# A change to a kernel

A Trainium2 kernel in raw Bass. Each change is traced through the code before it is run; then its result is given, and at the end why.

## The inputs

The reference program's inputs, by name, type and shape:

~~~text
x: float32 [8, 512, 256]
cond_256: float32 [8, 64]
L0_cond_q_right: float32 [4, 64]
L0_cond_spectral_gate: float32 [1, 1, 1, 64]
L0_ffn_W_in: float32 [256, 256]
L0_ffn_b_in: float32 [256]
L0_ffn_W_gate: float32 [256, 8]
L0_ffn_b_gate: float32 [8]
L0_ffn_W1: float32 [8, 256, 1024]
L0_ffn_b1: float32 [8, 1024]
L0_ffn_W2: float32 [8, 1024, 256]
L0_ffn_b2: float32 [8, 256]
L0_ffn_W_out: float32 [256, 256]
L0_ffn_b_out: float32 [256]
~~~

## The kernel

This version passes the check below. Parts that the changes do not touch are left out, as marked.

~~~python
import concourse.bass as bass
from concourse import mybir
from contextlib import ExitStack
def moe_program(nc, x, cond, q_right, gate, W_in, b_in, W_gate, b_gate, W1, b1, W2, b2, W_out, b_out, out):
    f32, f16, bf16, i32 = mybir.dt.float32, mybir.dt.float16, mybir.dt.bfloat16, mybir.dt.int32
    ALU, ACT, AX = mybir.AluOpType, mybir.ActivationFunctionType, mybir.AxisListType
    P = 128
    N, D = x.shape
    E, _, F = W1.shape
    KD, KF = D // P, F // P
    NT = N // P
    K = 2
    TS = 256
    H = TS // P
    NBIG = -((E * (TS - 1) - K * N) // TS)
    NUNIT = (K * N + E * (P - 1)) // P - NBIG * H
    NSTEP = NBIG + NUNIT
    NTILE = NBIG + (NUNIT + H - 1) // H
    NA = NBIG * H + NUNIT
    BROWS = NBIG * TS
    CH = D // 4
    NCOND = cond.shape[0]
    XG = 4
    NG = NT // XG
    NP = NT // 2
    LG = 2
# ... lines 27 to 32 stand in the diff
        def sb(name, shape, dt):
            return ctx.enter_context(nc.sbuf_tensor(name, shape, dt))
        def sem(name):
            return ctx.enter_context(nc.semaphore(name))
        bank = [ctx.enter_context(nc.psum_tensor(f"bank{i}", [P, 512], f32)) for i in range(8)]
        FB = [bank[i] for i in (0, 1, 6, 7)]
        XB = [bank[i] for i in (2, 3)]
# ... lines 40 to 43 left out
        ZB = [bank[i] for i in (0, 1, 4, 6, 5)]
        NZ = len(ZB)
        w1s = sb("w1s", [P, E, 2, KD, F], f16)
        w2s = sb("w2s", [P, E, 2, KF, D], f16)
        ident = sb("ident", [P, P], f32)
        ident16 = sb("ident16", [P, P], f16)
        ones = sb("ones", [P, P], f32)
        ones16 = sb("ones16", [P, P], f16)
        ones3 = sb("ones3", [3, P], bf16)
        before = sb("before", [P, P], f16)
        mask = sb("mask", [P, CH], f32)
        iota_row = sb("iota_row", [P, P], f32)
        iota_e = sb("iota_e", [P, E], f32)
        first_row = sb("first_row", [1, NSTEP], f32)
# ... lines 58 to 67 stand in the diff
        bgr = sb("bgr", [1, E], f32)
        b2b = sb("b2b", [P, E, D], f32)
        boutb = sb("boutb", [P, D], f32)
        wout = sb("wout", [P, KD, D], f32)
# ... lines 72 to 79 left out
        bT = sb("bT", [P, E * KF + KD], f32)
        bg = sb("bg", [P, E], f32)
        front1 = w1s[:, 1:E].bitcast(f32).rearrange("p e l k f -> p (e l k f)")
        front2 = w2s[:, 1:E].bitcast(f32).rearrange("p e l k f -> p (e l k f)")
        def cut1(at, n, pattern, **sizes):
            return front1[:, at:at + n].rearrange(pattern, **sizes)
        def cut2(at, n, pattern, **sizes):
# ... lines 87 to 93 stand in the diff
        b3f = front1[0:3, 12544:12544 + 3 * D].rearrange("p (q d) -> p q d", q=3)
        b3r = front1[0:3, 13312:13312 + 3 * D // 2].bitcast(bf16).rearrange("p (q d) -> p q d", q=3)
        bin3 = front1[0:3, 13696:13696 + D].bitcast(bf16)
        xt_sb = cut2(0, NT * D, "p (i t k c) -> p i t k c", t=2, k=KD, c=P)
        xt_t = cut2(0, NT * D, "p (t k c) -> p t k c", k=KD, c=P)
        lgt = cut2(12256, LG * 4 * P, "p (g c) -> p g c", g=LG)
        TE = NT * E
        lg, dl, ex, pr, t3 = (cut2(8192 + i * TE, TE, "p (t e) -> p t e", t=NT) for i in range(5))
        oh = cut2(9472, K * TE, "p (k t e) -> p k t e", k=K, t=NT)
# ... lines 103 to 109 stand in the diff
        small = sb("small", [P, 6, E], f32)
# ... lines 111 to 117 stand in the diff
        slot16 = sb("slot16", [P, 2, K, NT], f16)
        ptmp = sb("ptmp", [P, NA], f32)
        dmap = sb("dmap", [P, NA], f32)
        dst = sb("dst", [P, NA], i32)
        src = sb("src", [P, 2, NA], i32)
        tile_e = sb("tile_e", [1, NSTEP], i32)
        te = front2[0:1, 8192:8192 + 2 * NSTEP * E].rearrange("p (s a e) -> p s a e", s=2, a=NSTEP)
# ... lines 125 to 140 left out
        hf = sb("hf", [P, 1 + E], f32)
        hbr = sb("hbr", [P, 3, E], f32)
        h12 = sb("h12", [P, E, 2], f32)
        kk = sb("kk", [P, 6, E], f32)
# ... lines 145 to 155 stand in the diff
        MU = (2 * KF + 2 * KD) * TS
# ... lines 157 to 162 stand in the diff
        bpc = region[0:3, RR:RR + 2 * D].rearrange("p (s d) -> p s d", s=2)
        raw2 = region[:, RR + RAW:RR + 2 * RAW].rearrange("p (k d) -> p k d", k=KF)
        w1u = region[:, RR:RR + 2 * RAW].bitcast(f16).rearrange("p (s l k f) -> p s l k f", s=2, l=2, k=KD)
        ohb = region[:, 0:K * P * NT // 2].bitcast(f16).rearrange("p (k b c q) -> p k b c q", k=K, c=P, q=2)
        oha = region[:, 4096:4096 + K * NA * NT // 2].bitcast(f16).rearrange("p (k b c q) -> p k b c q", k=K, c=NA, q=2)
        CT = 2
        NS = NT // CT
        SF = CT * K * D
# ... lines 171 to 173 left out
        def pairs(i):
            at = fin1[:, i * SF:(i + 1) * SF] if i < NF1 else fin2[:, (i - NF1) * SF:(i - NF1 + 1) * SF]
            return at.rearrange("p (t k d) -> p t k d", t=CT, k=K)
# ... lines 177 to 179 left out
        XC = NT // 4
        xres = [region[:, (KF + 2 * KD) * TS:MU],
                w1s[:, 0].bitcast(f32).rearrange("p l k f -> p (l k f)"),
                w2s[:, 0].bitcast(f32).rearrange("p l k f -> p (l k f)"),
                region[:, RR + RAW:RR + 2 * RAW]]
        def residual(i):
            c, q = divmod(i, XC // CT)
            return xres[c][:, q * CT * D:(q + 1) * CT * D].rearrange("p (t d) -> p t d", t=CT)
# ... lines 188 to 191 left out
        s_w1, s_w2 = sem("w1_loaded"), sem("w2_loaded")
# ... lines 193 to 231 left out
        s_wsq = sem("weff_squared")
        s_sx = sem("z_scale_ready")
        s_zlo = sem("z_split")
        s_ho = sem("exponents_ready")
# ... lines 236 to 241 stand in the diff
        s_r0h, s_r0l = sem("first_rows_high"), sem("first_rows_low")
        s_mp = sem("mid_product")
        s_mf = sem("mid_relu")
        s_mh, s_mq = sem("mid_high"), sem("mid_split")
# ... lines 246 to 259 left out
        TH = NT // 2
        x_h, out_h, z_h = (a.rearrange("(h p t) d -> h p t d", h=2, p=P) for a in (x, out, zbuf))
        y_h = ybuf[0:K * N, :].rearrange("(h p t k) d -> h p t k d", h=2, p=P, k=K)
        def tokens(a, t, n):
            return a[t // TH][:, t % TH:t % TH + n]
        def quarter(j, i):
            if i < 2:
                return raw1[:, i, :], w1s[:, j, 0, i, :], w1s[:, j, 1, i, :], s12[:, j, 0:1].bitcast(f32)
            k = slice((i - 2) * KF // 2, (i - 1) * KF // 2)
            return tuple(a.rearrange("p k d -> p (k d)") for a in (raw2[:, k], w2s[:, j, 0, k], w2s[:, j, 1, k])
                         ) + (s12[:, j, 1:2].bitcast(f32),)
        def later(i, n):
            return not isinstance(i, int) or i >= n
        GT = (NBIG - 1) // E
# ... lines 274 to 277 left out
        def first_step(a):
            return a if a < NBIG else NBIG + (a - NBIG) * H
        def halves(a):
            return H if a < NTILE - 1 else NA - (NTILE - 1) * H
        def last_step(a):
            return first_step(a) + (0 if a < NBIG else halves(a) - 1)
        def place(v):
# ... lines 285 to 290 stand in the diff
            return mids[:, v % 2, l, b, :] if v < NBIG else midu[:, v % 2, l, b, :]
        def tiles(eng, step):
            for a in range(GT + 1):
                step(a, a % 2, 0, a - 1, (a + 2) // 2)
# ... lines 295 to 298 left out
            for a in range((E - 1) * GT + 1, NBIG):
# ... lines 300 to 303 left out
        def load_channels(eng, half):
            rows = slice(half * CH, (half + 1) * CH)
            with nc.allow_non_contiguous_dma(reason="a few hundred words, one per channel"):
                eng.dma_start(qsrc[rows, 4:4 + NCOND], cond.rearrange("c q -> q c")).then_inc(s_q, 16)
                eng.dma_start(qsrc[rows, 0:4], q_right.rearrange("c q -> q c")).then_inc(s_q, 16)
        def load_gate(eng, half):
            rows = slice(half * CH, (half + 1) * CH)
            with nc.allow_non_contiguous_dma(reason="one word per channel"):
                eng.dma_start(qsrc[rows, 4 + NCOND:5 + NCOND], gate.rearrange("c q -> q c")).then_inc(s_gt, 16)
        @block.sync
        def _(sp):
            load_channels(sp, 0)
            sp.dma_start(winr[:], W_in.rearrange("(k p) n -> p k n", p=P)).then_inc(s_win, 16)
            for g in range(NG):
                sp.dma_start(xin[:, g * XG:(g + 1) * XG], tokens(x_h, g * XG, XG)).then_inc(s_x[g], 16)
            sp.dma_start(wout[:], W_out.rearrange("(k p) n -> p k n", p=P)).then_inc(s_late, 16)
            sp.dma_start(boutb[:], b_out.partition_broadcast(P)).then_inc(s_late, 16)
            def load_w1(j):
# ... lines 322 to 328 stand in the diff
                    sp.wait_ge(s_wl, 4 * j)
# ... lines 330 to 335 stand in the diff
                if q == 2:
                    sp.wait_ge(s_yp, NBIG + H)
                if q == NS // 2 - 2:
                    sp.wait_ge(s_mp, 4 * (NSTEP - 1))
                for i in range(2 * q, 2 * q + 2):
# ... lines 341 to 347 stand in the diff
            sp.wait_ge(s_ord, 1)
            load_w1(0)
            load_w2(0)
            for i in range(2, NP):
                store_z(i)
            sp.wait_ge(s_f[H - 1], 16)
# ... lines 354 to 359 stand in the diff
                if a < NBIG and phase(a) == 2 and j < E:
                    load_w2(j)
                if NBIG + 1 <= a < NBIG + NS // 2 - 1:
                    load_residual(a - NBIG - 1)
            for q in range(NS // 2 - 2, NS // 2):
                load_residual(q)
            for p in range(2):
                sp.wait_ge(s_sc[p], sum(16 * halves(a) for a in range(p, NTILE, 2)))
            for i in range(2):
                sp.dma_start(pairs(i)[:, 0:1], tokens(y_h, i * CT, 1)).then_inc(s_y0[i], 16)
            for i in range(2, NS):
                sp.dma_start(pairs(i), tokens(y_h, i * CT, CT)).then_inc(s_yi[i], 16)
            sp.wait_ge(s_o, NS - 1)
            sp.dma_start(tokens(out_h, (NS - 2) * CT, CT), residual(NS - 2)).then_inc(s_st2, 16)
            for t in range(CT):
                sp.wait_ge(s_o, NS + t)
                sp.dma_start(tokens(out_h, (NS - 1) * CT + t, 1), residual(NS - 1)[:, t:t + 1]
                             ).then_inc(s_st2, 16)
            sp.wait_ge(s_st2, 16 * 3)
            sp.wait_ge(s_st, 16 * (NS - 2))
        @block.gpsimd
        def _(pool):
# ... lines 382 to 399 left out
            g.tensor_copy(ident16[:], ident[:])
# ... lines 401 to 406 left out
            g.iota(first_row[:, 0:NBIG], [[TS, NBIG]], base=0, channel_multiplier=0,
                   allow_small_or_imprecise_dtypes=True)
            g.iota(first_row[:, NBIG:NSTEP], [[P, NUNIT]], base=0, channel_multiplier=0,
                   allow_small_or_imprecise_dtypes=True)
            g.iota(t16[:], [[0, 2], [1, NT // 2]], base=1, channel_multiplier=NT // 2, allow_small_or_imprecise_dtypes=True)
            g.iota(iota16[:], [[1, P], [0, 2]], base=0, channel_multiplier=0, allow_small_or_imprecise_dtypes=True)
            g.iota(widx[:], [[1, K], [K * N // 2, 2]], base=0, channel_multiplier=0,
                   allow_small_or_imprecise_dtypes=True)
            g.iota(pad_row[:], [[P, NA]], base=K * N + 2, channel_multiplier=1,
                   allow_small_or_imprecise_dtypes=True)
            link(g.memset(scan_keep[:], 1.0))
            g.memset(scan_keep[:, :, 0:1], 0.0).then_inc(s_const, 1)
# ... lines 419 to 427 left out
            g.tensor_copy(bin3[:, 0:D], bpc[:, 0, :])
            g.tensor_copy(bin3[:, D:2 * D], bpc[:, 0, :]).then_inc(s_b3, 1)
            def table(j):
# ... lines 431 to 444 left out
                g.tensor_tensor(b1p[:, j, :], bT[:, 0:E * KF].rearrange("p (e c) -> p e c", e=E)[
                    :, bass.ds(e, 1), :].rearrange("p e c -> p (e c)"),
                    cbits[:, 2, 1, j:j + 1].bitcast(f32).to_broadcast([P, KF]), ALU.mult).then_inc(s_tab, 1)
            def gather(a):
                for h in range(halves(a)):
                    at = src[:, 1, a * H + h:a * H + h + 1]
                    g.indirect_dma_start(out=gx[:, a % 2, h, :], out_offset=None, in_=zbuf,
                                         in_offset=bass.IndirectOffsetOnAxis(ap=at, axis=0)
                                         ).then_inc(s_g[a % 2] if a else s_f[h], 16)
            def scatter(a):
                for h in range(halves(a)):
                    pool.wait_ge(s_ys, first_step(a) + 1 + (h if a >= NBIG else 0))
                    at = dst[:, a * H + h:a * H + h + 1]
                    g.indirect_dma_start(out=ybuf, out_offset=bass.IndirectOffsetOnAxis(ap=at, axis=0),
# ... lines 459 to 463 left out
            pool.wait_ge(s_ho, 1)
            table(0)
            for a in range(NTILE):
                if a + 2 < NTILE:
# ... lines 468 to 474 stand in the diff
                if a:
                    scatter(a - 1)
            scatter(NTILE - 1)
            for i in range(NS - 2):
                pool.wait_ge(s_o, i + 1)
                pool.dma_start(tokens(out_h, i * CT, CT), residual(i)).then_inc(s_st, 16)
        @block.scalar
        def _(act):
            s = nc.scalar
            load_channels(act, 1)
            act.dma_start(brow[0:E * KF, :], b1.rearrange("e (c p) -> (e c) p", p=P)).then_inc(s_brow, 16)
            act.dma_start(brow[E * KF:E * KF + KD, :], b_in.rearrange("(k p) -> k p", p=P)).then_inc(s_brow, 16)
# ... lines 487 to 494 left out
            def copy_xt(i):
                act.wait_ge(s_xtp, i + 1)
                s.activation(xt_sb[:, i].rearrange("p t k c -> p (t k c)"), TB[i % 2][:], ACT.Copy
                             ).then_inc(s_xt, 1)
            def exp(g):
                act.wait_ge(s_ml, g + 1)
                t = slice(g * LT, (g + 1) * LT)
# ... lines 502 to 508 stand in the diff
                s.activation(w1s[:, j, 0].rearrange("p k f -> p (k f)"), raw1.rearrange("p k f -> p (k f)"),
                             ACT.Square, accum_out=wss[:, 0:1]).then_inc(s_sq1, 1)
            def w2_squares(j):
                act.wait_ge(s_w2, 32 * (j + 1))
                s.activation(w2s[:, j, 0].rearrange("p k f -> p (k f)"), raw2.rearrange("p k f -> p (k f)"),
                             ACT.Square, accum_out=wss[:, 1:2]).then_inc(s_sq2, 1)
            def piece(j, i):
                act.wait_ge(s_s, j + 1)
                raw, high, _, scale = quarter(j, i)
                s.activation(high, raw, ACT.Copy, scale=scale).then_inc(s_wh, 1)
            def copy_logits(g):
                act.wait_ge(s_lgp, g + 1)
                s.activation(lgt[:, g], LB[g][:], ACT.Copy).then_inc(s_lgc, 1)
# ... lines 522 to 524 left out
            for i in range(NP // 2, NP):
# ... lines 526 to 528 left out
                if i == 9:
                    act.wait_ge(s_we, 1)
                    s.activation(zj[:], weff.rearrange("p k d -> p (k d)"), ACT.Square,
# ... lines 532 to 542 left out
            for i in range(4):
                piece(0, i)
            act.wait_ge(s_te, 1)
            act.wait_ge(s_ho, 1)
            act.wait_ge(s_r0p, 1)
# ... lines 548 to 554 stand in the diff
                s.activation(xsr[:, a % 2, :, rows],
                             XB[v % 2][:].bitcast(f16)[:, 0:2 * KD * n].rearrange("p (m t) -> p m t", m=2 * KD),
                             ACT.Copy).then_inc(s_xc, 1)
            def step(v):
                r = act.value_load(tile_e[0:1, v:v + 1], min_val=0, max_val=E - 1)
                n, j = cols(v), rank_of(v)
                if v < NBIG and (v == 0 or phase(v) == 0 and rank_of(v) > 0):
                    act.wait_ge(s_tab, j + 1)
                for b in range(4):
                    act.wait_ge(s_mp, v * 4 + (b + 1))
                    if v:
                        act.wait_ge(s_mq, v * 4 + (b - 3))
                    for c in range(2):
                        f = 2 * b + c
                        m = s.activation(midf[:, b, c * n:(c + 1) * n], FB[b][:, c * n:(c + 1) * n], ACT.Relu,
# ... lines 570 to 576 stand in the diff
                        w1_squares(j + 1)
                        w2_squares(j + 1)
                    if 0 < phase(v) < 3:
                        for i in range(2):
                            piece(j + 1, 2 * (phase(v) - 1) + i)
            for v in range(NSTEP):
                step(v)
            def copy_mix(i, par):
# ... lines 585 to 587 left out
                s.activation(zt[:, par].rearrange("p t k c -> p (t k c)"), bank[par][:], ACT.Copy).then_inc(s_zt, 1)
            def scale_first(i, par):
# ... lines 590 to 594 left out
                for t in range(CT):
                    if i < 2:
                        act.wait_ge(s_y0[i] if t == 0 else s_yi[i], 16)
                    s.activation(y1r[:, par, t, :], pairs(i)[:, t, 0, :], ACT.Copy,
                                 scale=route[:, 0, i * CT + t:i * CT + t + 1]).then_inc(s_y1, 1)
                if i >= 1:
                    copy_mix(i - 1, 1 - par)
            for p in range(2):
                act.wait_ge(s_sc[p], sum(16 * halves(a) for a in range(p, NTILE, 2)))
            for i in range(2):
                act.dma_start(pairs(i)[:, 1:2], tokens(y_h, i * CT + 1, 1)).then_inc(s_yi[i], 16)
# ... lines 606 to 608 left out
        def _(dve):
# ... lines 610 to 619 left out
            for at, n in ((1, 3), (7, 1), (9, 1), (14, 1)):
                v.memset(flat[:, at:at + n], -1.0)
            for rows, at, n in ((slice(0, CH), 17, 3), (slice(0, CH), 23, 1), (slice(CH, P), 18, 1),
                                (slice(CH, P), 21, 1)):
                last = v.memset(flat[rows, at:at + n], -1.0)
            link(last)
            dve.wait_ge(s_q, 16 * 4)
            def row(first, rows, r):
                t = qsrc[rows, first:first + 4].rearrange("p (c d) -> p c d", d=2)
                return t[:, ::(-1 if r & 2 else 1), ::(-1 if r & 1 else 1)]
            for half in range(2):
                rows = slice(half * CH, (half + 1) * CH)
                for k in range(2):
                    v.tensor_copy(lq[rows, k, :].rearrange("p (c d) -> p c d", d=2), row(4, rows, 2 * k + half))
# ... lines 634 to 655 left out
            v.tensor_copy(bT[:], bank[7][:, 0:E * KF + KD]).then_inc(s_bt, 1)
            dve.wait_ge(s_bt, 1)
            v.tensor_copy(binrep[:], bc(bT[:, E * KF:E * KF + KD].unsqueeze(2), [P, KD, P])).then_inc(s_rep, 1)
# ... lines 659 to 673 left out
            link(v.tensor_tensor(b1sq[:].rearrange("p e c -> p (e c)"), bT[:, 0:E * KF], bT[:, 0:E * KF], ALU.mult))
            link(v.tensor_tensor(binsq[:], bT[:, E * KF:E * KF + KD], bT[:, E * KF:E * KF + KD], ALU.mult))
# ... lines 676 to 683 left out
            def powers(j, at):
                dve.wait_ge(s_sp, j + 1)
                link(v.tensor_copy(wn[:, j], at))
# ... lines 687 to 697 left out
            def z_scale():
                dve.wait_ge(s_xm3, 1)
                v.tensor_copy(sqo[:, 1:1 + E], bank[5][:, 256:256 + E])
                link(v.tensor_scalar(zbd[:, 0:1], bank[5][:, 192:193], 2.0 * D, None, ALU.mult))
# ... lines 702 to 714 left out
            def expert_exponents():
                link(v.tensor_tensor(etmp[:], pick[:], bc(hf[:, 1:1 + E].unsqueeze(1), E8), ALU.mult))
# ... lines 717 to 719 left out
            def tile_ranks():
                v.tensor_tensor(cnt[:, 6, :], cnt[:, 4, :], small[:, 1, :], ALU.add)
                link(v.tensor_tensor(cnt[:, 7, :], small[:, 3, :], small[:, 2, :], ALU.add))
                for at, n, ends in ((0, NBIG, cnt[0:1, 6, :]), (NBIG, NUNIT, cnt[0:1, 7, :])):
                    last = v.tensor_tensor(te[:, 0, at:at + n], bc(first_row[:, at:at + n].unsqueeze(2), [1, n, E]),
                                           bc(ends.unsqueeze(1), [1, n, E]), ALU.is_ge)
                link(last)
                link(v.tensor_reduce(te[:, 1, :, 0], te[:, 0], AX.X, ALU.add))
# ... lines 728 to 734 stand in the diff
            dve.wait_ge(s_wg, 1)
            for g in range(LG):
                t = slice(g * LT, (g + 1) * LT)
                ie = bc(iota_e[:].unsqueeze(1), T3)
# ... lines 739 to 761 left out
                v.tensor_tensor(m16[:, :, t].rearrange("p e t -> p t e"), oh[:, 0, t], oh[:, 1, t], ALU.add
# ... lines 763 to 775 left out
            link(v.tensor_tensor_scan(incl[:].rearrange("p e t -> p (e t)"), scan_keep[:].rearrange("p e t -> p (e t)"),
                                      TB[0][:, E * NT:2 * E * NT], 0.0, ALU.mult, ALU.add))
            link(v.scalar_tensor_tensor(cnt[:, 0, :], incl[:, :, NT - 1], float(E), iota_e[:], ALU.mult, ALU.subtract))
# ... lines 779 to 781 left out
            link(v.tensor_tensor(pick[:], bc(iota_row[:, 0:E].unsqueeze(2), E8), bc(cnt[:, 1, :].unsqueeze(1), E8),
                                 ALU.is_equal))
            link(v.tensor_tensor(etmp[:], pick[:], bc(iota_row[:, 0:E].unsqueeze(1), E8), ALU.mult))
# ... lines 785 to 789 left out
            count = incl[:, :, NT - 1]
            link(v.tensor_copy(cnti[:, 0, :], count))
            v.tensor_scalar(small[:, 0, :], count, float(P - 1), None, ALU.add)
            link(v.tensor_scalar(cnti[:, 1, :], cnti[:, 0, :], K * N - TS, None, ALU.bitwise_and))
# ... lines 794 to 799 left out
            v.tensor_tensor(ohs[:, 0].rearrange("p t e -> p (t e)").rearrange("p (e t) -> p e t", e=E), sv[:],
                            bc(small[:, 1, :].unsqueeze(2), [P, E, NT]), ALU.is_ge)
            link(v.tensor_scalar(cnti[:, 3, :], cnti[:, 2, :], K * N - P, None, ALU.bitwise_and))
# ... lines 803 to 808 left out
            v.tensor_tensor(sv[:], sv[:], bc(cnt[:, 4, :].unsqueeze(2), [P, E, NT]), ALU.add)
            link(v.tensor_tensor(small[:, 5, :], small[:, 3, :], small[:, 4, :], ALU.add))
            over = ohs[:, 0].rearrange("p t e -> p (t e)").rearrange("p (e t) -> p e t", e=E)
            link(v.tensor_tensor(over, over, bc(small[:, 5, :].unsqueeze(2), [P, E, NT]), ALU.mult))
# ... lines 813 to 821 left out
            NB = NT // 2
            for k in range(K):
# ... lines 824 to 829 left out
                link(v.tensor_tensor(ohc[:], bc(iota16[:, 0:NA].unsqueeze(1), [P, NB, NA, 2]),
                                     bc(c.unsqueeze(2), [P, NB, NA, 2]), ALU.is_equal))
                z_low(8 + 3 * k)
                v.tensor_tensor(oha[:, k], ohc[:], bc(tt.unsqueeze(2), [P, NB, NA, 2]), ALU.mult).then_inc(s_oh, 1)
# ... lines 834 to 840 left out
            dve.wait_ge(s_ohp, K)
            found = bank[7][:, 0:2 * K * NA].rearrange("p (m c) -> p m c", m=2 * K)
            link(v.scalar_tensor_tensor(dhalf[:], found, 0.0, bc(widx[:].rearrange("p k h -> p (k h)").unsqueeze(2),
                                                                [P, 2 * K, NA]), ALU.is_gt, ALU.mult))
            link(v.tensor_reduce(ptmp[:], found.rearrange("p m c -> p c m"), AX.X, ALU.add))
            link(v.tensor_reduce(dsum[:], dhalf[:].rearrange("p m c -> p c m"), AX.X, ALU.add))
            link(v.scalar_tensor_tensor(dmap[:], ptmp[:], float(K), dsum[:], ALU.mult, ALU.add))
            link(v.scalar_tensor_tensor(ptmp[:], dmap[:], 0.0, pad_row[:], ALU.is_equal, ALU.mult))
            link(v.scalar_tensor_tensor(dst[:], dmap[:], -float(K), ptmp[:], ALU.add, ALU.add))
            link(v.tensor_scalar(src[:, 0, :], dmap[:], -float(K), 0.0, ALU.add, ALU.max))
            v.tensor_scalar(src[:, 1, :], src[:, 0, :], K.bit_length() - 1, None,
# ... lines 852 to 863 left out
            def y_out(v_):
# ... lines 865 to 867 left out
                if a >= 2:
                    dve.wait_ge(s_sc[a % 2], a // 2 * (16 * H))
                for h in range(H) if half is None else (half,):
                    o = h if half is None else 0
                    last = v.scalar_tensor_tensor(ysb[:, a % 2, h, :], YB[v_ % 2][:, o * D:(o + 1) * D],
                                                  cbits[:, 1, 1, bass.ds(r, 1)].bitcast(f32),
                                                  b2b[:, bass.ds(r, 1), :].rearrange("p e d -> p (e d)"),
                                                  ALU.mult, ALU.add)
                last.then_inc(s_ys, 1)
            def copy_w1(v_):
                u = v_ - NBIG
                if v_ < NSTEP:
# ... lines 880 to 884 left out
                    v.tensor_copy(w1u[:, u % 2].rearrange("p l k f -> p (l k f)"),
                                  w1s[:, bass.ds(r, 1)].rearrange("p e l k f -> p (e l k f)")
                                  ).then_inc(s_wu[u % 2], 1)
            def step(a):
                n, j = 2 * cols(a), rank_of(a)
                if NBIG - 2 <= a < NSTEP - 2:
                    ranks[a + 2] = rank_at(a + 2)
                for b in range(4):
                    dve.wait_ge(s_mf, a * 4 + (b + 1))
                    v.tensor_copy(mid_at(a, 0, b), midf[:, b, 0:n]).then_inc(s_mh, 1)
# ... lines 895 to 900 stand in the diff
                    for i in range(2):
                        piece(j + 1, 2 * (phase(a) - 1) + i)
                if a:
                    y_out(a - 1)
                else:
                    shares()
            def add_bias(i):
                dve.wait_ge(s_xf[i // 2], 16 * 2)
                v.tensor_tensor(residual(i), residual(i), bc(boutb[:].unsqueeze(1), [P, CT, D]), ALU.add
# ... lines 910 to 912 left out
            v.tensor_copy(xsr[:, 0, KD:2 * KD].rearrange("p m t -> p (m t)"), XB[1][:].bitcast(f16)[:, 0:KD * TS]
# ... lines 914 to 916 left out
            for a in range(NSTEP):
                step(a)
                if a >= NBIG - 2:
                    copy_w1(a + 2)
                i = a - NBIG - 2 * H - 2
                if 0 <= i < NS - NS // 4:
                    add_bias(i)
            y_out(NSTEP - 1)
            for i in range(NS - NS // 4, NS):
                add_bias(i)
            def finish(i, par):
                dve.wait_ge(s_op, i + 1)
                dve.wait_ge(s_xb, i + 1)
                v.tensor_tensor(residual(i), bank[2 + par][:].rearrange("p (t d) -> p t d", t=CT), residual(i),
                                ALU.add).then_inc(s_o, 1)
            def mix(i, par):
                if i >= 2:
                    dve.wait_ge(s_zp, i - 1)
                for t in range(CT):
                    dve.wait_ge(s_y1, i * CT + t + 1)
                    v.scalar_tensor_tensor(ztok[:, par, t, :], pairs(i)[:, t, 1, :],
                                                  route[:, 1, i * CT + t:i * CT + t + 1], y1r[:, par, t, :],
                                                  ALU.mult, ALU.add).then_inc(s_z, 1)
                if i >= 2:
                    finish(i - 2, par)
# ... lines 942 to 944 left out
            for t in range(CT):
                dve.wait_ge(s_op, NS + t)
                v.tensor_tensor(residual(NS - 1)[:, t], ENDB[t][:, 0:D], residual(NS - 1)[:, t], ALU.add
                                ).then_inc(s_o, 1)
        @block.tensor
        def _(pe):
            mm, tr = nc.tensor.matmul, nc.tensor.transpose
            NR = E * KF + KD
            pe.wait_ge(s_id, 1)
            for i in range(12):
                mm(bank[5][:, 0:P], ident[:], ident[:], start=True, stop=True)
            pe.wait_ge(s_brow, 16 * 2)
            tr(bank[7][:, 0:NR], brow[:], ident[0:NR, 0:NR]).then_inc(s_btp, 1)
            def x_pair(i):
# ... lines 959 to 962 left out
                for t in range(2):
                    for k in range(KD):
                        last = tr(TB[i % 2][:, (t * KD + k) * P:(t * KD + k + 1) * P],
                                  xin[:, 2 * i + t, k * P:(k + 1) * P], ident[:])
                last.then_inc(s_xtp, 1)
            def logits_half(g):
                pe.wait_ge(s_xt, (g + 1) * NP // 2)
                for k in range(KD):
                    for q in range(LQ4):
                        t = g * LT + q * (LT // LQ4)
                        last = mm(LB[g][q * (P // LQ4):(q + 1) * (P // LQ4), :], wg[:, k, :],
# ... lines 974 to 980 left out
            def z_pair(i):
                if i >= NZ:
                    pe.wait_ge(s_zlo, i - NZ + 1)
# ... lines 984 to 991 left out
            def rows_of_slots(k):
                pe.wait_ge(s_ohu, k + 1)
                pe.wait_ge(s_oh, k + 1)
                for t in range(NT):
                    half, i = divmod(t, NT // 2)
                    m = 2 * k + half
                    last = mm(bank[7][:, m * NA:(m + 1) * NA], ohb[:, k, t // 2, :, t % 2],
                              oha[:, k, t // 2, :, t % 2], start=(i == 0), stop=(i == NT // 2 - 1))
# ... lines 1000 to 1004 left out
            for ki in range(KD):
                for kj in range(KD):
                    mm(bank[1][:, ki * D:(ki + 1) * D], rt[:, kj, ki * P:(ki + 1) * P], winr[:, kj, :],
                       start=(kj == 0), stop=(kj == KD - 1))
            for kd in range(KD):
                for kj in range(KD):
                    last = mm(bank[6][:, kd * D:(kd + 1) * D], winr[:, kj, kd * P:(kd + 1) * P], rt[:, kj, :],
# ... lines 1012 to 1018 left out
            for ki in range(KD):
                for kd in range(KD):
                    mm(bank[7][:, 128 + ki * E:128 + (ki + 1) * E], wefft[:, kd, ki * P:(ki + 1) * P], wgr[:, kd, :],
                       start=(kd == 0), stop=(kd == KD - 1))
            pe.wait_ge(s_rep, 1)
            for kd in range(KD):
                mm(bank[7][:, 192:192 + E], binrep[:, kd, :], wgr[:, kd, :], start=(kd == 0), stop=False)
            mm(bank[7][:, 192:192 + E], ones[0:1, :], bgr[:], start=False, stop=True).then_inc(s_wgp, 1)
            for i in range(5, 8):
                x_pair(i)
            def norms(j, at):
                pe.wait_ge(s_sq1, j + 1)
                pe.wait_ge(s_sq2, j + 1)
                mm(at, ones[:], wss[:], start=True, stop=True).then_inc(s_sp, 1)
# ... lines 1033 to 1040 left out
            tr(bank[5][0:1, 0:P], xmax[:, NG + 1:NG + 2], ident[:]).then_inc(s_xm1, 1)
# ... lines 1042 to 1048 left out
            mm(bank[5][:, 256:256 + E + 2], ones[:], bss[:], start=True, stop=True)
            mm(bank[5][:, 192:193], ones[0:1, :], xtop[:], start=True, stop=True).then_inc(s_xm3, 1)
            for i in range(2, NP):
                z_pair(i)
                if i == 2:
                    pe.wait_ge(s_m, LG)
                    m_et = m16[:].rearrange("p e t -> p (e t)")
                    mm(TB[0][:, 0:E * NT], before[:], m_et, start=True, stop=True)
                    mm(TB[0][:, E * NT:2 * E * NT], ones16[:], m_et, start=True, stop=True).then_inc(s_rank, 1)
# ... lines 1058 to 1061 left out
            def w1_at(e, l, k, c):
                return w1s[:, bass.ds(e, 1), l, k, c * P:(c + 1) * P].rearrange("p e f -> p (e f)")
            def w2_at(e, l, c):
                return w2s[:, bass.ds(e, 1), l, c, :].rearrange("p e f -> p (e f)")
            def turn_tile(par, count):
                pe.wait_ge(s_g[par], count * (16 * H))
# ... lines 1068 to 1088 stand in the diff
                    for c in range(2):
# ... lines 1090 to 1113 stand in the diff
                    for c in range(2):
                        o = FB[b][:, c * P:(c + 1) * P]
                        f = slice((2 * b + c) * P, (2 * b + c + 1) * P)
                        for k in range(KD):
                            mm(o, w1u[:, u % 2, 0, k, f], xs[:, par, 0, k, rows], start=(k == 0), stop=False)
                            mm(o, w1u[:, u % 2, 0, k, f], xs[:, par, 1, k, rows], start=False, stop=False)
                            last = mm(o, w1u[:, u % 2, 1, k, f], xs[:, par, 0, k, rows], start=False,
                                      stop=(k == KD - 1))
                    last.then_inc(s_mp, 1)
                    if b == 1 and v + 1 < NSTEP:
                        turn_unit(v + 1)
            def second_unit(v, e):
                pe.wait_ge(s_ys, v - 1)
                for b in range(4):
                    pe.wait_ge(s_mq, v * 4 + (b + 1))
                    for c in range(2):
                        f = 2 * b + c
                        for l, w in ((0, 0), (1, 0), (0, 1)):
                            last = mm(YB[v % 2][:, 0:D], midu[:, v % 2, l, b, c * P:(c + 1) * P], w2_at(e, w, f),
                                      start=(f == 0 and l == 0 and w == 0), stop=(f == KF - 1 and w == 1))
                last.then_inc(s_yp, 1)
            def second_layer(a, par, e):
                if later(a, 2):
                    pe.wait_ge(s_ys, a - 1)
                for b in range(4):
                    pe.wait_ge(s_mq, a * 4 + (b + 1))
                    for c in range(2):
                        f = 2 * b + c
                        for l, w in ((0, 0), (1, 0), (0, 1)):
                            for h in range(H):
                                last = mm(YB[par][:, h * D:(h + 1) * D],
                                          mids[:, par, l, b, c * TS + h * P:c * TS + (h + 1) * P], w2_at(e, w, f),
                                          start=(f == 0 and l == 0 and w == 0 and h == 0),
                                          stop=(f == KF - 1 and w == 1), skip_group_check=True)
                last.then_inc(s_yp, 1)
            def expert(a):
                return pe.value_load(tile_e[0:1, bass.ds(a, 1)], min_val=0, max_val=E - 1)
            def tile(a, par, g, t, turns):
                e = expert(a)
                if isinstance(a, int) and a == 0 or t == 0:
                    pe.wait_ge(s_wl, g * 4 + 2)
                split = not isinstance(a, int) or g + 1 < E
                first_layer(a, par, e, turns, g + 1 if t == 1 and split else None, g + 2 if t == 2 and split else None)
                if later(a, 1):
                    last = expert(a - 1)
                    if isinstance(a, int) and a == 1 or t == 1:
                        pe.wait_ge(s_wl, g * 4 + 4)
                    second_layer(a - 1, 1 - par, last)
            for h in range(H):
# ... lines 1163 to 1169 stand in the diff
            for v in range(NBIG, NSTEP):
                first_unit(v)
                if v == NBIG:
                    second_layer(v - 1, (v - 1) % 2, expert(v - 1))
                else:
                    second_unit(v - 1, expert(v - 1))
            second_unit(NSTEP - 1, expert(NSTEP - 1))
            def project(i, par):
# ... lines 1178 to 1180 left out
                for t in range(CT):
                    for k in range(KD):
                        last = mm(bank[2 + par][:, t * D:(t + 1) * D], zt[:, par, t, k, :], wout[:, k, :],
                                  start=(k == 0), stop=(k == KD - 1))
                last.then_inc(s_op, 1)
            def mix_t(i, par):
                if i >= 2:
                    pe.wait_ge(s_zt, i - 1)
                for t in range(CT):
                    pe.wait_ge(s_z, i * CT + t + 1)
                    for k in range(KD):
                        last = tr(bank[par][:, (t * KD + k) * P:(t * KD + k + 1) * P],
                                  ztok[:, par, t, k * P:(k + 1) * P], ident[:])
                last.then_inc(s_zp, 1)
                if i >= 1:
                    project(i - 1, 1 - par)
# ... lines 1197 to 1199 left out
            for t in range(CT):
                for k in range(KD):
                    last = mm(ENDB[t][:, 0:D], zt[:, (NS - 1) % 2, t, k, :], wout[:, k, :], start=(k == 0),
# ... lines 1203 to 1206 left out
def kernel(**inputs):
# ... lines 1208 to 1213 left out
    for name in _ARGS:
# ... lines 1215 to 1220 left out
        args.append(nc.dram_tensor(f"in_{name}", a.shape, _mybir.dt.from_np(a.dtype), kind="ExternalInput").ap())
    shape = _np.shape(inputs['x'])
    out = nc.dram_tensor("out_0", (shape[0] * shape[1], shape[2]), _mybir.dt.float32, kind="ExternalOutput").ap()
# ... lines 1224 to 1226 left out
~~~

## The check

Each version is built for the chip and then run in the instruction-level simulator with its race detector on. The run must end, and the outputs must be finite and agree with the reference within bounds. A version can fail by a data race, a semaphore race, a deadlock, NaN or inf, wrong values, a read of memory that it has not written, or a refusal by the build. The simulator fills memory that was never written with NaN and refuses most reads of bytes that still belong to an earlier tile. The race detector takes semaphore waits and drains, with what follows from them, as order. Queue order serves between TensorE's matmuls and transposes, except in the row-tile case below; on another engine it does not order a compute instruction's write after an earlier compute instruction's read, whatever the distance. It also counts as data races, when nothing orders them, two engines on one PSUM bank and 32-partition quadrant, reads included; two matmuls from different row tiles of one tiling mode into one bank and quadrant; and two Pool instructions in which different Q7 cores both read or both write the same 16 partitions, the cores being counted from each operand's start partition. A wait on an engine's compute instruction covers its earlier compute instructions. Most reads of SBUF or PSUM bytes last written under another tensor's name are refused, padding included.

## Change 1, to the kernel above

~~~diff
--- before.py
+++ after.py
@@ -27,6 +27,7 @@
     LQ4 = 4
     LT = NT // LG
     zbuf = nc.dram_tensor("z_by_token", (N, 2 * D), f16, kind="Internal").ap()
+    rowbuf = nc.dram_tensor("rows_by_slot", (2 * TS, 2 * D), f16, kind="Internal").ap()
     ybuf = nc.dram_tensor("y_by_choice", (K * N + NA * P, D), f32, kind="Internal").ap()
     ctx = ExitStack()
     with ctx:
@@ -58,10 +59,8 @@
         t16 = sb("t16", [P, NT], f16)
         iota16 = sb("iota16", [P, P, 2], f16)
         widx = sb("widx", [P, K, 2], f32)
-        dhalf = sb("dhalf", [P, 2 * K, NA], f32)
         dsum = sb("dsum", [P, NA], f32)
         pad_row = sb("pad_row", [P, NA], f32)
-        scan_keep = sb("scan_keep", [P, E, NT], f32)
         qsrc = sb("qsrc", [P, 4 + NCOND + 1], f32)
         wgr = sb("wgr", [P, KD, E], f32)
         brow = sb("brow", [E * KF + KD, P], f32)
@@ -87,7 +86,12 @@
             return front2[:, at:at + n].rearrange(pattern, **sizes)
         xin = cut1(0, NT * D, "p (t d) -> p t d", t=NT)
         zst = cut1(0, NT * D, "p (s c) -> p s c", s=NP).bitcast(f16).rearrange(
-            "p s (t l d) -> p s t l d", t=2, l=2)
+            "p s (c l k) -> p s c l k", c=2 * P, l=2)
+        scan_keep = cut1(8192, E * NT, "p (e t) -> p e t", e=E)
+        zj = front1[:, 8448:8448 + D].bitcast(bf16)
+        dhalf = cut1(8704, 2 * K * NA, "p (m c) -> p m c", m=2 * K)
+        m16 = front1[:, 9000:9000 + E * NT // 2].bitcast(f16).rearrange("p (e t) -> p e t", e=E)
+        pick = cut1(9200, E * E, "p (a e) -> p a e", a=E)
         rt, weff, wefft = (cut1(10240 + i * KD * D, KD * D, "p (k d) -> p k d", k=KD) for i in range(3))
         binrep = cut1(11776, KD * P, "p (k d) -> p k d", k=KD)
         winr = cut1(12032, KD * D, "p (k d) -> p k d", k=KD)
@@ -103,7 +107,6 @@
         ohs = cut2(9984, K * TE, "p (k t e) -> p k t e", k=K, t=NT)
         incl, sv = (cut2(10496 + i * TE, TE, "p (e t) -> p e t", e=E) for i in range(2))
         ohc = front2[:, 11008:11008 + NA * NT // 2].bitcast(f16).rearrange("p (b c q) -> p b c q", c=NA, q=2)
-        m16 = sb("m16", [P, E, NT], f16)
         mx = sb("mx", [P, 6, NT], f32)
         route = sb("route", [P, K, NT], f32)
         cnt = sb("cnt", [P, 8, E], f32)
@@ -111,7 +114,6 @@
         cnti = sb("cnti", [P, 4, E], i32)
         order_i = sb("order_i", [P, E], i32)
         pre = sb("pre", [P, E, E], f32)
-        pick = sb("pick", [P, E, E], f32)
         etmp = sb("etmp", [P, E, E], f32)
         slot = sb("slot", [P, K, NT], f32)
         sloti = sb("sloti", [P, 3, K, NT], i32)
@@ -145,11 +147,12 @@
         cbits = sb("cbits", [P, 3, 2, E], i32)
         b1p = sb("b1p", [P, E, KF], f32)
         b1sq = sb("b1sq", [P, E, KF], f32)
-        zj = sb("zj", [P, 2 * D], bf16)
         RAW = KD * F
         region = sb("region", [P, (3 * KF + 2 * KD) * TS + 4 * H * D + 2 * RAW], f32)
         midf = region[:, 0:KF * TS].rearrange("p (b c) -> p b c", b=4)
         xs = region[:, KF * TS:(KF + 2 * KD) * TS].bitcast(f16).rearrange("p (s l k t) -> p s l k t", s=2, l=2, k=KD)
+        xsv = region[:, KF * TS:(KF + 2 * KD) * TS].bitcast(f16).rearrange("p (s j l k i) -> p s j l k i", s=2, j=4 * H, l=2, k=KD)
+        gq = sb("gq", [P, 2, 4 * H, 2 * D // 4], f16)
         xsr = region[:, KF * TS:(KF + 2 * KD) * TS].bitcast(f16).rearrange("p (s m t) -> p s m t", s=2, m=2 * KD)
         mids = region[:, (KF + 2 * KD) * TS:(3 * KF + 2 * KD) * TS].bitcast(f16).rearrange(
             "p (s l b c) -> p s l b c", s=2, l=2, b=4)
@@ -157,6 +160,7 @@
         midu = region[:, MU:MU + KF * TS].bitcast(f16).rearrange("p (s l b c) -> p s l b c", s=2, l=2, b=4)
         RG = (3 * KF + 2 * KD) * TS
         gx = region[:, RG:RG + 2 * H * D].bitcast(f16).rearrange("p (s h d) -> p s h d", s=2, h=H)
+        gxv = gx.rearrange("p s h (c m) -> p s h c m", m=2 * KD)
         ysb = region[:, RG + 2 * H * D:RG + 4 * H * D].rearrange("p (s h d) -> p s h d", s=2, h=H)
         RR = RG + 4 * H * D
         raw1 = region[:, RR:RR + RAW].rearrange("p (k f) -> p k f", k=KD)
@@ -236,6 +240,9 @@
         s_tab = sem("tables_ready")
         s_rte = sem("shares_ready")
         s_g = [sem(f"rows_gathered{i}") for i in range(2)]
+        s_bw = [sem(f"rows_bounced_out{i}") for i in range(2)]
+        s_br = [sem(f"rows_bounced_in{i}") for i in range(2)]
+        s_xv = sem("rows_turned")
         s_xp, s_xc = sem("rows_transposed"), sem("turned_rows_copied")
         s_f = [sem(f"first_rows_gathered{i}") for i in range(H)]
         s_r0p = sem("first_rows_transposed")
@@ -285,6 +292,8 @@
             return (v, None) if v < NBIG else (NBIG + (v - NBIG) // H, (v - NBIG) % H)
         def rows_done(a):
             return 16 * (H * ((a + 1) // 2 - 1) + halves(a))
+        def turned(v):
+            return 1 if v == 1 else v - NBIG + 2
         def cols(v):
             return TS if v < NBIG else P
         def mid_at(v, l, b):
@@ -322,7 +331,7 @@
                 e = sp.value_load(order_i[0:1, j:j + 1], min_val=0, max_val=E - 1)
                 if j:
                     sp.wait_ge(s_wl, 4 * j - 2)
-                sp.dma_start(raw1[:], W1[bass.ds(e, 1)].rearrange("e (k p) f -> p (e k) f", p=P)).then_inc(s_w1, 16)
+                sp.dma_start(raw1[:], W1[bass.ds(e, 1)].rearrange("e (p k) f -> p (e k) f", p=P)).then_inc(s_w1, 16)
             def load_w2(j):
                 e = sp.value_load(order_i[0:1, j:j + 1], min_val=0, max_val=E - 1)
                 if j:
@@ -330,6 +339,18 @@
                 sp.dma_start(raw2[:], W2[bass.ds(e, 1)].rearrange("e (k p) f -> p (e k) f", p=P)).then_inc(s_w2, 16)
                 sp.dma_start(b2b[:, j, :], b2[bass.ds(e, 1), :].rearrange("e d -> (e d)").partition_broadcast(P)
                              ).then_inc(s_w2, 16)
+            def bounce(a):
+                sp.wait_ge(s_g[a % 2], rows_done(a))
+                if a >= 4:
+                    sp.wait_ge(s_br[a % 2], 64 * (a // 2 - 1))
+                rows = rowbuf[a % 2 * TS:(a % 2 + 1) * TS, :]
+                sp.dma_start(rows.rearrange("(h p) d -> p h d", h=H), gx[:, a % 2]).then_inc(s_bw[a % 2], 16)
+                sp.wait_ge(s_bw[a % 2], 16 * (a // 2))
+                if a >= 4:
+                    sp.wait_ge(s_xv, a - 3)
+                for q in range(4):
+                    sp.dma_start(gq[32 * q:32 * (q + 1), a % 2],
+                                 rows.rearrange("(j i) (q c) -> q i j c", j=4 * H, q=4)[q]).then_inc(s_br[a % 2], 16)
             def load_residual(q):
                 if q == 0:
                     sp.wait_ge(s_yp, NBIG)
@@ -341,7 +362,7 @@
                     sp.dma_start(residual(i), tokens(x_h, i * CT, CT)).then_inc(s_xf[q], 16)
             def store_z(i):
                 sp.wait_ge(s_zlo, i + 1)
-                sp.dma_start(tokens(z_h, 2 * i, 2), zst[:, i].rearrange("p t l d -> p t (l d)")
+                sp.dma_start(tokens(z_h, 2 * i, 2), zst[:, i].rearrange("p (t c) l k -> p t (c l k)", t=2)
                              ).then_inc(s_zst, 16)
             for i in range(2):
                 store_z(i)
@@ -354,6 +375,8 @@
             load_w1(1)
             load_w2(1)
             for a in range(NTILE):
+                if a + 2 < NBIG:
+                    bounce(a + 2)
                 j = rank_of(a) + 2
                 if a < NBIG and phase(a) == 1 and j < E:
                     load_w1(j)
@@ -468,7 +491,10 @@
                     if a == 0:
                         pool.wait_ge(s_r0p, 1)
                     else:
-                        pool.wait_ge(s_xp, last_step(a))
+                        if a == 1 or a >= NBIG:
+                            pool.wait_ge(s_xp, turned(last_step(a)))
+                        else:
+                            pool.wait_ge(s_bw[a % 2], 16 * (a // 2))
                     gather(a + 2)
                 if a < NBIG and phase(a) == 2 and rank_of(a) + 1 < E:
                     table(rank_of(a) + 1)
@@ -502,7 +528,7 @@
                 s.activation(ex[:, t], dl[:, t], ACT.Exp).then_inc(s_exp, 1)
             def z_out(i):
                 act.wait_ge(s_zpr, i + 1)
-                s.activation(zst[:, i, :, 0, :], ZB[i % NZ][:].rearrange("p (t d) -> p t d", t=2), ACT.Copy,
+                s.activation(zst[:, i, :, 0, :], ZB[i % NZ][:].rearrange("p (c k) -> p c k", k=KD), ACT.Copy,
                              scale=sx[:, 0:1].bitcast(f32)).then_inc(s_zc, 1)
             def w1_squares(j):
                 act.wait_ge(s_w1, 16 * (j + 1))
@@ -548,7 +574,7 @@
             s.activation(xsr[:, 0, 0:KD].rearrange("p m t -> p (m t)"), XB[0][:].bitcast(f16)[:, 0:KD * TS], ACT.Copy
                          ).then_inc(s_r0h, 1)
             def copy_rows(v):
-                act.wait_ge(s_xp, v)
+                act.wait_ge(s_xp, turned(v))
                 a, half = place(v)
                 n = cols(v)
                 rows = slice(0, TS) if half is None else slice(half * P, (half + 1) * P)
@@ -570,7 +596,7 @@
                                          bias=b1p[:, bass.ds(r, 1), f:f + 1].rearrange("p e c -> p (e c)"),
                                          scale=cbits[:, 0, 1, bass.ds(r, 1)].bitcast(f32))
                     m.then_inc(s_mf, 1)
-                    if b == 1 and v + 1 < NSTEP:
+                    if b == 1 and (v == 0 or NBIG <= v + 1 < NSTEP):
                         copy_rows(v + 1)
                 if v < NBIG and j + 1 < E:
                     if phase(v) == 0:
@@ -728,7 +754,7 @@
                 v.tensor_scalar(tile_e[:], te[:, 1, :, 0], float(E - 1), None, ALU.min).then_inc(s_te, 1)
             def z_low(i):
                 dve.wait_ge(s_zc, i + 1)
-                v.scalar_tensor_tensor(zst[:, i, :, 1, :], ZB[i % NZ][:].rearrange("p (t d) -> p t d", t=2),
+                v.scalar_tensor_tensor(zst[:, i, :, 1, :], ZB[i % NZ][:].rearrange("p (c k) -> p c k", k=KD),
                                        sx[:, 0:1].bitcast(f32), zst[:, i, :, 0, :], ALU.mult, ALU.subtract
                                        ).then_inc(s_zlo, 1)
             T3 = [P, LT, E]
@@ -895,6 +921,10 @@
                     dve.wait_ge(s_mh, a * 4 + (b + 1))
                     v.tensor_tensor(mid_at(a, 1, b), midf[:, b, 0:n], mid_at(a, 0, b),
                                     ALU.subtract).then_inc(s_mq, 1)
+                    if b == 1 and 2 <= a + 1 < NBIG:
+                        dve.wait_ge(s_br[(a + 1) % 2], 64 * ((a + 1) // 2))
+                        v.transpose(xsv[:, (a + 1) % 2].rearrange("p j l k i -> p j (l k) i"),
+                                    gq[:, (a + 1) % 2].rearrange("p j (c m) -> p j m c", m=2 * KD)).then_inc(s_xv, 1)
                     if a < NBIG and b == 2 and phase(a) == 1 and j + 1 < E:
                         powers(j + 1, XB[a % 2][:, 0:2])
                 if a < NBIG and 0 < phase(a) < 3 and j + 1 < E:
@@ -1068,21 +1098,25 @@
                 for h in range(H):
                     for m in range(2 * KD):
                         last = tr(XB[par][:].bitcast(f16)[:, m * TS + h * P:m * TS + (h + 1) * P],
-                                  gx[:, par, h, m * P:(m + 1) * P], ident16[:])
+                                  gxv[:, par, h, :, m], ident16[:])
                 last.then_inc(s_xp, 1)
             def turn_unit(v):
                 a, h = place(v)
                 pe.wait_ge(s_g[a % 2], rows_done(a))
                 for m in range(2 * KD):
                     last = tr(XB[v % 2][:].bitcast(f16)[:, m * P:(m + 1) * P],
-                              gx[:, a % 2, h, m * P:(m + 1) * P], ident16[:])
+                              gxv[:, a % 2, h, :, m], ident16[:])
                 last.then_inc(s_xp, 1)
             def first_layer(a, par, e, count, rank=None, read=None):
                 if isinstance(a, int) and a == 0:
                     pe.wait_ge(s_r0h, 1)
                     pe.wait_ge(s_r0l, 1)
+                elif isinstance(a, int) and a == 1:
+                    pe.wait_ge(s_xc, 1)
                 else:
-                    pe.wait_ge(s_xc, a)
+                    pe.wait_ge(s_xv, a - 1)
+                early = isinstance(a, int) and a < 2
+                rows = [xs[:, par, l, k, :] if early else xsv[:, par, :, l, k, :] for l in range(2) for k in range(KD)]
                 for b in range(4):
                     if later(a, 1):
                         pe.wait_ge(s_mf, a * 4 + (b - 3))
@@ -1090,24 +1124,23 @@
                         o = FB[b][:, c * TS:(c + 1) * TS]
                         for k in range(KD):
                             w = w1_at(e, 0, k, 2 * b + c)
-                            mm(o, w, xs[:, par, 0, k, :], start=(k == 0), stop=False)
-                            mm(o, w, xs[:, par, 1, k, :], start=False, stop=False)
-                            last = mm(o, w1_at(e, 1, k, 2 * b + c), xs[:, par, 0, k, :], start=False,
-                                      stop=(k == KD - 1))
+                            mm(o, w, rows[k], start=(k == 0), stop=False)
+                            mm(o, w, rows[KD + k], start=False, stop=False)
+                            last = mm(o, w1_at(e, 1, k, 2 * b + c), rows[k], start=False, stop=(k == KD - 1))
                     last.then_inc(s_mp, 1)
                     if b == 1:
                         if rank is not None:
                             norms(rank, XB[par][:, 0:2])
                         if read is not None:
                             pe.wait_ge(s_s, read)
+                        if isinstance(a, int) and a == 0:
+                            turn_tile(1, count)
                         if isinstance(a, int) and a == NBIG - 1:
                             turn_unit(NBIG)
-                        else:
-                            turn_tile(1 - par, count)
             def first_unit(v):
                 u, par = v - NBIG, place(v)[0] % 2
                 rows = slice(place(v)[1] * P, (place(v)[1] + 1) * P)
-                pe.wait_ge(s_xc, v)
+                pe.wait_ge(s_xc, turned(v))
                 pe.wait_ge(s_wu[u % 2], u // 2 + 1)
                 for b in range(4):
                     pe.wait_ge(s_mf, v * 4 + (b - 3))
@@ -1163,7 +1196,7 @@
                 pe.wait_ge(s_f[h], 16)
                 for m in range(2 * KD):
                     at = m % KD * TS + h * P
-                    last = tr(XB[m // KD][:].bitcast(f16)[:, at:at + P], gx[:, 0, h, m * P:(m + 1) * P], ident16[:])
+                    last = tr(XB[m // KD][:].bitcast(f16)[:, at:at + P], gxv[:, 0, h, :, m], ident16[:])
             last.then_inc(s_r0p, 1)
             pe.wait_ge(s_te, 1)
             tiles(pe, tile)
~~~

### Trace

1. Hunks in order.
 - DRAM `rowbuf` is added.
 - `dhalf`, `scan_keep`, `m16`, `pick`, `zj` become views in `front1`.
 - `zst` becomes channel-major `(c l k)`.
 - `xsv`, `gxv` views and tensor `gq` are added.
 - Semaphores `s_bw`, `s_br`, `s_xv` and helper `turned` are added.
 - W1 is loaded as `(p k)`.
 - `bounce` on SP and its call are added; `store_z` is reshaped.
 - Pool gathers wait on `s_bw` for middle tiles.
 - `z_out`, `z_low` and `copy_rows` change, and `copy_rows` runs less often.
 - DVE gains `v.transpose`.
 - PE reads `gxv`, waits `s_xv`, and drops most `turn_tile` calls.

2. Sizes. `CH = D // 4` with two halves covering 128 partitions gives D=256, KD=2. Four b's of two chunks give KF=8, F=1024. `xin` ending at 8192 gives NT=32, N=4096. E=8 fits the views. Then NBIG=25, NUNIT=21, NSTEP=46, NTILE=36, NA=71.

3. Do the moved views overlap? `scan_keep` is 8192..8448, `zj` (512 bf16) 8448..8704, `dhalf` 4·71=284 words to 8988, `m16` 9000..9128, `pick` 9200..9264. `rt` begins at 10240 and `xin`/`zst` end at 8192. They are disjoint among the printed views, and all carry the name `w1s`.

4. When are those bytes overwritten? Each expert takes 2048 words of `front1`, so 8192..10240 is rank 5. Its first writer is `w1_squares(5)`, in the phase-0 step of rank 4. ACT reaches that after waits on PE and DVE results of many tiles. The last printed `pick` read, in `expert_exponents`, precedes `s_ho`, for which ACT waits. `m16`, `dhalf` and `scan_keep` are consumed while routing. No early overwrite follows. Left-out lines could hold another view there, but none is printed.

5. Space: `gq` is 2·8·128·2 = 4096 bytes. Removed are 1136+1024+512+256+1024 = 3952, so growth is 144 bytes. The total cannot be formed from the printed lines.

6. Does the channel permutation agree? `z_out` splits column d as c·2+k. `store_z` flattens `(c l k)`, so a token column is 4c+m with m = 2l+k. `gxv[:, par, h, :, m]` turned puts c on the partition. W1 `(p k)` puts channel 2p+k on partition p. The operands match, and squares summed over W1 are unaffected. The first tile uses `m // KD` as l, `m % KD` as k: consistent.

7. Does the bounce reproduce this? Row h·128+p is also j·32+i with j<8. `rows.rearrange("(j i) (q c) -> q i j c")[q]` is [32,8,128], like `gq[32q:32q+32, a%2]`. Inside, c·4+m is read as `p j m c`, [128,8,4,32]. The Trainium skill's VectorE page states that the DVE transpose works on 32×32 blocks. Thus output partition 32q+c, position i, holds row j·32+i and channel lane 32q+c. That is `xsv[p, j, l, k, i]`. The matmul streams `xsv[:, par, :, l, k, :]`, [128,8,32], j outer: 256 columns in row order. Operands are f16 in SBUF, four dims at most. The output AP is flat with 256 elements; no printed rule rejects unequal dim structure.

8. Counts. Tile 1: PE at a=0 calls `turn_tile(1, 1)`, waiting `s_g[1]`≥32, and `s_xp` becomes 1. Unit 25 makes 2, unit 26 makes 3. `turned(1)`=1, `turned(25)`=2, `turned(26)`=3: equal. `copy_rows` runs at v=0 and v=24..44, so `s_xc` follows the same numbers. `s_xv` for tile t is t-1: DVE at a=1..23 turns tiles 2..24, and PE waits a-1.

9. Bounce counts. Tile 2: `s_g[0]`≥32, `s_bw[0]`=16, `s_br[0]`=64; DVE waits 64·(2//2)=64. Tile 4: SP waits `s_br[0]`≥64, writes, `s_bw[0]`=32, then `s_xv`≥1, which is tile 2 turned. Tile 24: `s_bw[0]`=192, `s_br[0]`=768. Pool at a=24 waits 16·12=192. At a=23 it waits `s_bw[1]`≥176, eleven odd tiles 3..23. At a=25 it waits `s_xp`≥`turned(26)`=3.

10. Can different increments meet one wait? Four loads share `s_br`, but each wait is for their full sum. The next four loads wait for `s_xv`, after DVE has passed. The next `s_bw` increment of a parity needs gather(a+2), after Pool's wait. `s_g` increments likewise follow SP's use through `s_bw`. The DMA page's warning about partial counts is met: every threshold is a full total with no later transfer in flight.

11. Is `gq` or `rowbuf` overwritten early? `rowbuf` writes follow completed `s_br`; its reads follow completed `s_bw`; `gq` writes follow `s_xv`≥a-3. Gather into `gx` follows `s_r0p` for tile 0, `s_bw`, or `s_xp` for tile 1 and units. All close.

12. Is the transpose into `xsv` racing PE? At DVE step a, b=1, the slot was read by tile a-1. DVE has waited `s_mf`≥4a+2, which ACT posted after `s_mp`≥4a+2, which PE posted after finishing tile a-1's first layer. For unit 25, `copy_rows(25)` follows `s_mp`≥98, after tile 23. Closed.

13. Is XB still ordered without alternating turns? Norms at a=2 write XB[0], read last for the first rows; `s_r0h` and `s_r0l` cover that. At a=5 they write XB[1], last read by `copy_rows(1)`; PE waited `s_xc`≥1. Later norms follow DVE's `powers` read through `s_s` and `s_xv`. `turn_unit(25)` on XB[1] comes after the norms of a=17. Units alternate behind `s_xc`.

14. Deadlock? DVE step a needs bounce(a+1), made by SP at iteration a-1. `load_w1(j)` at phase-1 iteration a needs the pieces at the end of DVE step a; that step's tile is already bounced. `load_w2` one iteration later needs step a+1, whose tile a+2 was bounced at iteration a. gather(a+1) in Pool iteration a-1 needs scatter(a-3), thus y_out in step a-2, earlier. Bounce(a) needs `s_xv` a-3 from step a-3, also earlier. No cycle.

15. Weighing: every printed count, layout and lifetime closes. The riskiest new access is the DVE write into `xsv`, closed by `dve.wait_ge(s_mf, a * 4 + (b + 1))`, with `pe.wait_ge(s_xv, a - 1)` on the reader. What remains is builder acceptance of the 3-D moving operand and multi-dim transpose, and SBUF room. The forecast is that it passes.

Verdict before the run: it passes the check (chance of passing: 77 in 100).

### Result

The version passed the check. It also gave the right result on a Trainium2 chip.

## Why change 1 passed

A near version failed with a data race:

~~~text
RaceCondition: Single-core race (core 0)
WRITE(region) without proper synchronization with prior op WRITE(region) that updates rows_bounced_in0 to 16, but this WRITE only waited on rows_bounced_in0 >= 0. The prior op is SDMA packets on HWDGE queue of SP (qSPDynamicHW) engines 0,1,2,3,4,5,6,7,8,9,10,11,12,13,14,15 (#36 on engine 0).
Prior Instruction I-170 :  SP DMACopy wait:S[rows_bounced_out0]>=16 out=[dt.float16@region_set+10240:[[26624, 32], [128, 8], [1, 128]]] in=[dt.float16@rows_by_slot_set:[[512, 32], [16384, 8], [1, 128]]] queue=qSPDynamicHW mode=Copy oob_is_err=True cce_op=AluOpType.bypass single_packet=False ant_dge_precooked=True  update:S[rows_bounced_in0]+=16
[cut]
~~~

From that version to this one (the hunks that bear on the fault; 5 others are left out):

~~~diff
--- before.py
+++ after.py
@@ -153,10 +153,9 @@
         xs = region[:, KF * TS:(KF + 2 * KD) * TS].bitcast(f16).rearrange("p (s l k t) -> p s l k t", s=2, l=2, k=KD)
         xsv = region[:, KF * TS:(KF + 2 * KD) * TS].bitcast(f16).rearrange("p (s j l k i) -> p s j l k i", s=2, j=4 * H, l=2, k=KD)
+        gq = sb("gq", [P, 2, 4 * H, 2 * D // 4], f16)
         xsr = region[:, KF * TS:(KF + 2 * KD) * TS].bitcast(f16).rearrange("p (s m t) -> p s m t", s=2, m=2 * KD)
         mids = region[:, (KF + 2 * KD) * TS:(3 * KF + 2 * KD) * TS].bitcast(f16).rearrange(
             "p (s l b c) -> p s l b c", s=2, l=2, b=4)
         MU = (2 * KF + 2 * KD) * TS
-        gq = region[:, (2 * KF + 2 * KD) * TS:(2 * KF + 2 * KD) * TS + 2 * H * D].bitcast(f16).rearrange(
-            "p (s j c) -> p s j c", s=2, j=4 * H)
         midu = region[:, MU:MU + KF * TS].bitcast(f16).rearrange("p (s l b c) -> p s l b c", s=2, l=2, b=4)
         RG = (3 * KF + 2 * KD) * TS
~~~

The easiest place to break was the storage of `gq`, which four SP DMAs fill while DVE is still in the previous step. `gq = sb("gq", [P, 2, 4 * H, 2 * D // 4], f16)` gives it bytes of its own.

The near version placed `gq` at word `(2 * KF + 2 * KD) * TS` = 5120 of `region`, over 1024 words. That is exactly `mids` slot 1, l=0. The message's I-170 writes f16 offset 10240, which is word 5120: the first tile-2 load, raising `rows_bounced_in0` to 16. The second writer is cut off. It is likely DVE's `v.tensor_copy(mid_at(a, 0, b), midf[:, b, 0:n])` at a=1, b=0, on words 5120 to 5375. DVE's wait on `s_br` comes only at b==1, after that copy, which fits "only waited on rows_bounced_in0 >= 0".

The deciding rule is in the message: a write to the bytes that an earlier SP DMA writes needs a wait between the two. With `gq` separate, the printed waits suffice: `sp.wait_ge(s_xv, a - 3)` before a refill, and `s_br` at 64 per tile before the transpose.

The passing version wins back 3952 of the 4096 bytes by moving five tensors into `front1`; they are disjoint there and, as far as the printed lines show, finished before rank 5's weights arrive.

The trace in hindsight. Steps 5 and 11 decided it: `gq` is counted as its own 4096 bytes, and its refill follows `s_xv`. Step 3 showed that the moved views are disjoint.

Step 15 names the DVE write into `xsv` as riskiest; the near run points at `gq`'s storage instead. Step 4 rests partly on left-out lines for the last uses of the moved views and for `s_ho`.

The result settles step 15's doubts: the build accepts the moving operand with its extra dimension and the multi-dimensional transpose, and SBUF has room for the 144-byte growth. The chip run also gave the right result.

To carry over. When a DMA staging buffer is added to a pipelined kernel, list every other view of its bytes and check that each writer of them is ordered with the DMA, including writes that come before the consumer's wait in the same step.
